# A change to a kernel

A Trainium2 kernel in Tile. Each change is traced through the code before it is run; then its result is given, and at the end why.

## The inputs

From the reference program:

~~~python
kernel_name = 'mk_macaron_d2_jaxref_r4_a1a2ec'
~~~

The reference program's inputs, by name, type and shape:

~~~text
L0_attn_x: float32 [8, 512, 256]
L0_attn_Wv: float32 [256, 256]
L0_attn_Wk: float32 [256, 256]
L0_attn_bk: float32 [256]
L0_attn_Wq: float32 [256, 256]
L0_attn_bq: float32 [256]
L0_attn_Wo: float32 [256, 256]
L0_ffn_w_gate: float32 [704, 256]
L0_ffn_w_up: float32 [704, 256]
L0_ffn_w_down: float32 [256, 704]
L1_attn_wq: float32 [256, 256]
L1_attn_aq: float32 [16, 256]
L1_attn_bq: float32 [256, 16]
L1_attn_wk: float32 [256, 256]
L1_attn_ak: float32 [16, 256]
L1_attn_bk: float32 [256, 16]
L1_attn_wv: float32 [256, 256]
L1_attn_av: float32 [16, 256]
L1_attn_bv: float32 [256, 16]
L1_attn_wo: float32 [256, 256]
L1_attn_ao: float32 [16, 256]
L1_attn_bo: float32 [256, 16]
L1_ffn_gamma_x: float32 [256]
L1_ffn_gamma_slot: float32 [256]
L1_ffn_slot_embeds: float32 [8, 128, 256]
L1_ffn_w1: float32 [256, 1024]
L1_ffn_w2: float32 [1024, 256]
~~~

## The kernel

This version passes the check below. Parts that the changes do not touch are left out, as marked.

~~~python
from contextlib import ExitStack
import numpy as np
import concourse.bacc as bacc
import concourse.bass as bass
import concourse.tile as tile
from concourse import mybir
from concourse._compat import with_exitstack
from concourse.bass_utils import run_bass_kernel_spmd
from concourse.masks import make_identity
FP = mybir.dt.float32
BF = mybir.dt.bfloat16
I32 = mybir.dt.int32
AF = mybir.ActivationFunctionType
ALU = mybir.AluOpType
AX = mybir.AxisListType
PSUM = bass.MemoryType.PSUM
P = 128
D = 256
KD = D // P
S = 512
NT = S // P
FF = 704
FH = FF // 2
NFC = (FF + P - 1) // P
HEADS = 16
HD = D // HEADS
HPT = P // HD
RANK = 16
SLOTS = 1024
NS = SLOTS // P
HID = 1024
NH = HID // P
DECAY = 0.99
LN_EPS = 1e-5
NORM_EPS = 1e-12
QBLK = 16
SHRINK = 1.0 - 2.0**-22
FLOOR = 1.2 * 2.0**22
STEEP = (2.0**22 / 5.7) ** 0.5
WIDE = 5
NARROW = 6
XBUFS = 4
HIDS = 2
SLACK = 0.3
SHARE = {"front": 1.0, "back": 0.9, "experts": 1.15}
BEHIND = 60.0
AFTER = 40.0
class Meter:
    LOADS = {AF.Exp: "exp", AF.Gelu: "gelu", AF.Silu: "silu", AF.Sigmoid: "sigmoid"}
    HOP = 0.12
    BYTES, LANDS = 220e3, 1.4
    RUN = 0.0036
    STRETCH = 3.413
    HOLE = 0.3
    def __init__(self, nc):
        self._nc = nc
        self.at = dict.fromkeys(("PE", "DVE", "ACT", "POOL", "SP"), 0.0)
        self._written, self._used = {}, {}
        self._table, self._mode = None, None
        self.end, self.last = 0.0, None
        self.moved = 0.0
        self.far = set()
        self.stretch, self.worked, self.full = self.STRETCH, 0.0, False
        self.banks = set()
        self.holds = {"DVE": [], "POOL": []}
        self.kept, self.fill = None, None
        self.tensor = _Engine(self, "PE", nc.tensor)
        self.vector = _Engine(self, "DVE", nc.vector)
        self.scalar = _Engine(self, "ACT", nc.scalar)
        self.gpsimd = _Engine(self, "POOL", nc.gpsimd)
        self.sync = _Engine(self, "SP", nc.sync)
    def used(self, t):
        return self._used.get(t.tensor.name, 0.0)
    def not_before(self, t, at):
        for k in self._pieces(t):
            self._used[k] = (None, at)
    def _pieces(self, x):
        if x.tensor.name in self.far:
            return [(x.tensor.name, 0)]
        pitch, free = x.ap[0][0], x.ap[1:]
        first = x.offset % pitch if pitch else x.offset
        last = first + sum(s * (n - 1) for s, n in free)
        return [(x.tensor.name, k) for k in range(first // 512, last // 512 + 1)]
    def begins(self, engine, aps):
        at = self.at[engine]
        for x in aps:
            if x is aps[0] and x.tensor.name in self.far:
                continue
            for k in self._pieces(x):
                who, t = self._written.get(k, (engine, 0.0))
                at = max(at, t if who == engine else t + self.HOP)
        for k in self._pieces(aps[0]) if aps[0].tensor.name not in self.far else ():
            who, t = self._used.get(k, (engine, 0.0))
            at = max(at, t if who == engine else t + self.HOP)
        return at
    def emit(self, engine, op, call, args, kwargs):
        aps = [x for x in (*args, *kwargs.values()) if isinstance(x, bass.AP)]
        if engine == "DVE" and self.fill:
            while self.begins(engine, aps) > self.at[engine] + self.HOLE and self.fill():
                pass
        at, cost = self.begins(engine, aps), self.cost(engine, op, args, kwargs, aps)
        if self.shares(engine, op, aps):
            other = self.holds["POOL" if engine == "DVE" else "DVE"]
            for a, b in sorted(other):
                if a < at + cost and at < b:
                    at = b
            other[:] = [x for x in other if x[1] > at - 20.0]
            self.holds[engine].append((at, at + cost))
        cost *= self.slow(at, cost) if engine == "PE" else 1.0
        at += cost
        self.at[engine] = self.end = at
# ... lines 112 to 124 left out
    def shares(self, engine, op, aps):
        if engine == "DVE":
            ins = sum(x.tensor.name not in self.banks for x in aps[1:])
            return ins > 1 or (op == "tensor_scalar" and self.banks.isdisjoint(x.tensor.name for x in aps))
        return engine == "POOL" and len(aps) > 1
    def slow(self, at, cost):
        while at >= self.stretch:
            if self.worked < 0.05 * self.STRETCH:
                self.full = False
            elif self.worked > 0.9 * self.STRETCH:
                self.full = True
            self.stretch, self.worked = self.stretch + self.STRETCH, 0.0
        times = 1.0 if self.full else 2.0
        self.worked += cost * times
        return times
    def flush(self):
        kept, self.kept = self.kept, None
        for x in kept or ():
            self.emit(*x)
    def cost(self, engine, op, args, kwargs, aps):
# ... lines 145 to 162 left out
        if engine == "ACT":
            func = self.LOADS.get(args[2] if op == "activation" else None)
            swap = 1.3 if func and func != self._table else 0.0
            self._table = func or self._table
            return swap + 0.17 + 0.85 * n
        if engine == "DVE":
            if op == "reciprocal":
                return 0.19 + 6.3 * n
            if op == "tensor_scalar" and "accum_out" not in kwargs and self.banks.isdisjoint(x.tensor.name for x in aps):
                return 0.19 + 0.53 * n
            return 0.19 + 1.04 * n
        return (1.0 if ALU.pow in (*args, *kwargs.values()) else 0.4) + 2.1 * n
class _Engine:
    def __init__(self, meter, name, engine):
        self._meter, self._name, self._engine = meter, name, engine
    def __getattr__(self, op):
        call = getattr(self._engine, op)
        def emit(*args, **kwargs):
            m = self._meter
            if self._name == "PE" and m.kept:
                m.flush()
                m.kept = []
            if self._name != "PE" and m.kept is not None:
                m.kept.append((self._name, op, call, args, kwargs))
            else:
                m.emit(self._name, op, call, args, kwargs)
        return emit
class Lane:
    def __init__(self, name):
        self.name = name
        self.units = []
        self.gen = None
        self.banks, self.needs, self.token = "", (), False
        self.later = []
        self.spent = 0.0
        self.places = [0, 1]
        self.slabs, self.narrow, self.held = None, NARROW, None
class Chain:
    def __init__(self, steps, needs=(), places=None, first=False):
        self.steps, self.needs, self.places = list(steps), needs, places
        self.place = None
        self.ready = 0.0
        self.first = first
@with_exitstack
def macaron(ctx: ExitStack, tc: tile.TileContext, a: dict, out: bass.AP):
    nc = Meter(tc.nc)
    B = out.shape[0]
    const = ctx.enter_context(tc.tile_pool(name="const", bufs=1))
    xres = ctx.enter_context(tc.tile_pool(name="xres", bufs=1))
    small = ctx.enter_context(tc.tile_pool(name="small", bufs=6))
    psum = ctx.enter_context(tc.tile_pool(name="psum", bufs=1, space=PSUM))
    slab = ctx.enter_context(tc.tile_pool(name="slab", bufs=1))
    dram = ctx.enter_context(tc.tile_pool(name="dram", bufs=1, space=bass.MemoryType.DRAM))
    ctx.enter_context(tc.manual_schedule())
    W = D + 1
    free = {"p": [(0.0, k) for k in range(3)], "o": [(0.0, k) for k in range(2)]}
    taken, kept = [], {}
    def take(kind, name, shape, keep=False):
        at, slot = free[kind].pop(0)
        t = psum.tile(shape, FP, tag=f"{kind}{slot}", name=name, bufs=1)
        nc.not_before(t, at)
        nc.banks.add(t.tensor.name)
        if keep:
            kept[name] = kind, slot, t
        else:
            taken.append((kind, slot, t))
        return t
    def pair(name):
        return take("p", name, [P, 2, 512])
    def one(name, keep=False):
        return take("o", name, [P, 512], keep)
    def drop(name):
        taken.append(kept.pop(name))
    def settle():
        for kind, slot, t in taken:
            free[kind].append((nc.used(t), slot))
            free[kind].sort()
        taken.clear()
    def wide(lane, name, *shape):
        return shaped(lane.slabs.tile([P, 1104], FP, tag=f"wide_{lane.name}", name=name, bufs=WIDE), shape)
    def narrow(lane, name, *shape):
        return shaped(lane.slabs.tile([P, 512], FP, tag=f"narrow_{lane.name}", name=name, bufs=lane.narrow), shape)
    def shaped(t, shape):
        n = int(np.prod(shape))
        if len(shape) == 1:
            return t[:, :n]
        if len(shape) == 2:
            return t[:, :n].rearrange("p (a b) -> p a b", b=shape[1])
        return t[:, :n].rearrange("p (a b c) -> p a b c", b=shape[1], c=shape[2])
    xs = {}
    def load_x(b):
        xs[b] = xres.tile([P, NT, D], FP, tag="x", name=f"x{b}", bufs=XBUFS)
        nc.sync.dma_start(out=xs[b], in_=a["L0_attn_x"][b].rearrange("(c p) d -> p c d", p=P))
    def store_x(b):
        nc.sync.dma_start(out=out[b].rearrange("(c p) d -> p c d", p=P), in_=xs.pop(b))
    def weight(name, shape, src, pool=const):
        t = pool.tile(shape, FP, tag=name, name=name)
        nc.sync.dma_start(out=t, in_=src)
        return t
    def rows(src):
        return src.rearrange("(c p) d -> p c d", p=P)
    ident = const.tile([P, P], FP, tag="ident", name="ident")
    make_identity(tc.nc, ident)
    identb = const.tile([P, P], BF, tag="identb", name="identb")
    nc.vector.tensor_copy(identb, ident)
    causalb = const.tile([P, 2, P], BF, tag="causalb", name="causalb")
    causalT = const.tile([P, P], FP, tag="causalT", name="causalT")
    for t, pattern, cm in ((causalb, [[0, 2], [-1, P]], 1), (causalT, [[1, P]], -1)):
        nc.gpsimd.memset(t, 0.0)
        nc.gpsimd.affine_select(
            out=t, in_=t, pattern=pattern, compare_op=ALU.is_ge, fill=-1e30, base=0, channel_multiplier=cm
        )
    neghalf = const.tile([P, NS], FP, tag="neghalf", name="neghalf")
    nc.gpsimd.memset(neghalf, -0.5)
    nmx = []
    for u in range(2):
        t = const.tile([P, NT, P], FP, tag=f"nmx{u}", name=f"nmx{u}")
        nc.gpsimd.memset(t, 0.0)
        nmx.append(t)
    def power(src, n, name):
        r = small.tile([P, NS], FP, tag="power", name=name)
        nc.gpsimd.tensor_tensor(out=r[:, :n], in0=src, in1=neghalf[:, :n], op=ALU.pow)
        return r[:, :n]
    ys, numbers = {}, []
    def normalise(lane, b, tiles, unit):
        mixes = unit == "dispatch"
        ys.setdefault(b, {})
        numbers.append(b)
        nm = f"{unit[:3]}_{b}_{len(numbers)}"
        if mixes and not ys[b]:
            ys[b]["all"] = wide(lane, f"y_{nm}", NT, W)
            nc.gpsimd.memset(ys[b]["all"][:, :, D:], 1.0)
        for t in tiles:
            if mixes:
                ys[b][t] = ys[b]["all"][:, t, :D]
            elif unit == "ffn":
                y = narrow(lane, f"y_{nm}_{t}", 2, D)
                ys[b][t], ys[b]["room", t] = y[:, 0, :], y[:, 1, :]
            elif t % 2 == 0:
                y = narrow(lane, f"y_{nm}_{t}", 2, D)
                ys[b][t], ys[b][t + 1] = y[:, 0, :], y[:, 1, :]
        n = len(tiles)
        st = small.tile([P, NT, 6], FP, tag="st", name=f"st_{nm}")
        mv = small.tile([P, NT, 2], FP, tag="mv", name=f"mv_{nm}")
        cs = small.tile([P, NT], FP, tag="cs", name=f"cs_{nm}")
        scale = []
        def moments():
            for k, t in enumerate(tiles):
                nc.vector.bn_stats(out=st[:, k, :], in_=xs[b][:, t, :])
                nc.vector.bn_aggr(out=mv[:, k, :], in_=st[:, k, :])
            nc.vector.tensor_scalar(cs[:, :n], mv[:, :n, 1], LN_EPS, None, ALU.add)
            scale.append(power(cs[:, :n], n, f"rstd_{nm}"))
        def norm():
            rstd = scale.pop()
            nsq = small.tile([P, NT], FP, tag="nsq", name=f"nsq_{nm}")[:, :n]
            nc.vector.tensor_tensor(nsq, rstd, rstd, ALU.mult)
            nc.vector.tensor_tensor(nsq, nsq, mv[:, :n, 1], ALU.mult)
            nc.vector.tensor_scalar(nsq, nsq, float(D), NORM_EPS**2, ALU.mult, ALU.max)
            rn = power(nsq, n, f"rn_{nm}")
            c = small.tile([P, NT], FP, tag="c", name=f"c_{nm}")[:, :n]
            nc.vector.scalar_tensor_tensor(c, rstd, float(D) ** 0.5, rn, ALU.mult, ALU.mult)
            scale.append(c)
        def rows_of_tile(k, t, y):
            nc.vector.tensor_scalar(
                y, xs[b][:, t, :], mv[:, k, 0:1], scale[0][:, k : k + 1], ALU.subtract, ALU.mult
            )
        steps = [(None, moments)] + [(None, norm)] * mixes
        for k, t in enumerate(tiles):
            ys[b].setdefault("tokens", []).append(("y", nm, t))
            steps.append((("y", nm, t), lambda k=k, t=t, y=ys[b][t]: rows_of_tile(k, t, y)))
        lane.later.append(Chain(steps))
    def enter(lane, b, unit):
        yield "", (), None
        for t in range(0, NT, 2):
            normalise(lane, b, (t, t + 1), unit)
    def columns(lane, src, name):
        ps = pair(f"tr_{name}")
        for c in range(NT):
            for d in range(KD):
                nc.tensor.transpose(ps[:, d, c * P : (c + 1) * P], src[c][:, d * P : (d + 1) * P], ident)
        dst = wide(lane, f"yT_{name}", KD, S)
        nc.scalar.copy(dst, ps)
        return dst
    def quantise_steps(v, room, n, name, tiles):
        v3 = v.rearrange("p (n k) -> p n k", k=QBLK)
        big = room.bitcast(BF)
        t = {}
        def largest():
            t["scale"], t["rec"] = tiles(n, name)
            nc.vector.tensor_reduce(t["scale"], v3, AX.X, ALU.max, apply_absolute_value=True)
        def scales():
            nc.vector.tensor_scalar(t["scale"], t["scale"], -1.0 / 6.0, -1e-12, ALU.mult, ALU.min)
            nc.vector.reciprocal(t["rec"], t["scale"])
            nc.vector.tensor_scalar(t["rec"], t["rec"], -SHRINK, None, ALU.mult)
        def times(kind):
            nc.vector.tensor_tensor(v3, v3, t[kind].unsqueeze(2).to_broadcast([P, n, QBLK]), ALU.mult)
        def rounded(op):
            nc.vector.scalar_tensor_tensor(v, big, FLOOR, v, ALU.add, op)
        return [
            largest,
            scales,
            lambda: times("rec"),
            lambda: nc.scalar.activation(big, v, AF.Square, scale=STEEP),
            lambda: rounded(ALU.add),
            lambda: rounded(ALU.subtract),
            lambda: times("scale"),
        ]
    def run(steps):
        for step in steps:
            step()
    BLK = 32
    NB = P // BLK
    def sent(step):
        step.sent = True
        return step
    def through_hbm(turn, dst, n, name):
        t = {}
        def away():
            turn()
            t["d"] = d = dram.tile([P, NB, n], FP, tag=f"d{n}", name=f"d_{name}", bufs=6)
            nc.far.add(d.tensor.name)
            z = dst().rearrange("p (b n) -> p b n", b=NB)
            to = d.rearrange("(b i) a n -> i b a n", b=NB)
            for k in range(NB):
                nc.sync.dma_start(out=to[:, :, k, :], in_=z[BLK * k : BLK * (k + 1)])
        def back():
            nc.sync.dma_start(out=dst(), in_=t["d"].rearrange("p a n -> p (a n)"))
        return [away, sent(back)]
    def blocks(dst, src):
        nc.vector.transpose(dst, src)
    few = const.tile([P, BLK], FP, tag="few", name="few")
    nc.gpsimd.memset(few, 0.0)
    def spread_later(lane, fill_few, n, rows, needs, token, name):
        t = {}
        def away():
            z = small.tile([P, BLK], FP, tag="z", name=f"z_{name}", bufs=2)
            fill_few()
            nc.vector.transpose(z, few)
            t["d"] = d = dram.tile([n, P], FP, tag=f"row{n}", name=f"row_{name}", bufs=6)
            nc.far.add(d.tensor.name)
            for k in range(NB):
                nc.sync.dma_start(out=d[:, BLK * k : BLK * (k + 1)], in_=z[BLK * k : BLK * k + n, :])
        def back():
            row = t["d"].rearrange("(o n) p -> o (n p)", o=1)
            nc.sync.dma_start(out=rows(), in_=row.to_broadcast([P, n * P]))
        lane.later.append(Chain([(None, away), (token, sent(back))], needs, first=True))
    def quantise_later(lane, v, room, n, name, token, needs=()):
        def tiles(n, name):
            return [
                lane.held.tile([P, n], FP, tag=f"{kind}{n}_{lane.name}_{chain.place}", name=f"{kind}_{name}", bufs=1)
                for kind in ("scale", "rec")
            ]
        steps = quantise_steps(v, room, n, name, tiles)
        chain = Chain([(None, step) for step in steps[:-1]] + [(token, steps[-1])], needs, lane.places)
        lane.later.append(chain)
    def project(dst, yT, w, o):
        for d in range(KD):
            nc.tensor.matmul(dst, w[:, d, o * P : (o + 1) * P], yT[:, d, :], start=(d == 0), stop=(d == KD - 1))
    def project_tokens(dst, yT, w, tiles=range(NT)):
        for t in tiles:
            for d in range(KD):
                nc.tensor.matmul(
                    dst[:, t // 2, (t % 2) * D : (t % 2 + 1) * D],
                    yT[:, d, t * P : (t + 1) * P],
                    w[:, d, :],
                    start=(d == 0),
                    stop=(d == KD - 1),
                )
    def tokens(ps):
        return ps.rearrange("p u (c d) -> p (u c) d", c=2)
    w_in = const.tile([P, KD, 2 * FF], FP, tag="w_in", name="w_in")
    w_dn = const.tile([P, NFC, D], FP, tag="w_dn", name="w_dn")
    seT = const.tile([P, KD, SLOTS], FP, tag="seT", name="seT")
    w1g = const.tile([P, KD, HID], FP, tag="w1g", name="w1g")
    Wvo = const.tile([P, KD, D], FP, tag="Wvo", name="Wvo")
    dec = const.tile([P, S], FP, tag="dec", name="dec")
    half = const.tile([P, 2], FP, tag="half", name="half")
    mark = const.tile([P, 2], FP, tag="mark", name="mark")
    unmark = const.tile([P, 2], FP, tag="unmark", name="unmark")
    lora = {n: const.tile([P, KD, D], FP, tag=f"eff{n}", name=f"eff{n}") for n in "qkvo"}
    wt = {}
    def ffn_weights(prep):
        nw = 2 * FF // P
        full, rest = FF // P, FF % P
        gu = prep.tile([P, nw, D], FP, tag="gu", name="gu")
# ... lines 448 to 454 left out
        def room_of(n, name):
            return prep.tile([P, NT * D // 2], FP, tag="e", name=f"e_{name}", bufs=2)[:, : n // 2]
        def in_prep(n, name):
            return [prep.tile([P, n], FP, tag=f"{kind}{n}", name=f"{kind}_{name}") for kind in ("scale", "rec")]
# ... lines 459 to 469 left out
    def other_weights(lane, prep):
        nc.gpsimd.memset(w_dn[FF % P :, NFC - 1, :], 0.0)
        dn = prep.tile([P, KD, FF], FP, tag="dn", name="dn")
        nc.sync.dma_start(out=dn, in_=rows(a["L0_ffn_w_down"]))
        for d in range(KD):
            e = prep.tile([P, FF // 2], FP, tag=f"e{d}", name=f"e_dn_{d}")
# ... lines 476 to 498 left out
        WvT = prep.tile([P, KD, D], FP, tag="WvT", name="WvT")
        ps = one("tr_wv")
# ... lines 501 to 506 left out
        decls = prep.tile([P, NT - 1], FP, tag="decls", name="decls")
# ... lines 508 to 514 left out
        ps = one("wvo")
# ... lines 516 to 551 left out
        gxs = prep.tile([P, KD], FP, tag="gxs", name="gxs")
# ... lines 553 to 555 left out
        ss = prep.tile([P, NS], FP, tag="ss", name="ss")
        sq = prep.tile([P, KD, D], FP, tag="WvT", name="sq")[:, 0, :]
# ... lines 558 to 575 left out
        nm = f"f{tag}_{b}"
        y = ys.pop(b)
        yTs, hs, hTs = {}, {}, {}
        def rows_quantised(t):
            needs = [k for k in y["tokens"] if k[2] == t]
            quantise_later(lane, y[t], y["room", t][:, : D // 2], D // QBLK, f"x_{nm}_{t}", ("x", nm, t), needs)
        def rows_turned(t):
            ps = one(f"tr_{nm}_{t}")
            for d in range(KD):
                nc.tensor.transpose(ps[:, d * P : (d + 1) * P], y[t][:, d * P : (d + 1) * P], ident)
            yTs[t] = y["room", t].rearrange("p (d t) -> p d t", d=KD)
            nc.scalar.copy(yTs[t], ps[:, : KD * P].rearrange("p (d t) -> p d t", d=KD))
# ... lines 588 to 606 left out
        def hidden_turned(t):
            h = hs.pop(t).rearrange("p u n -> p (u n)")
            ps = pair(f"hTp_{nm}_{t}")
            for f in range(NFC):
                nc.tensor.transpose(ps[:, f // 4, (f % 4) * P : (f % 4 + 1) * P], h[:, f * P : (f + 1) * P], ident)
            hTs[t] = hT = wide(lane, f"hT_{nm}_{t}", NFC, P)
            nc.scalar.copy(hT, ps.rearrange("p u (c t) -> p (u c) t", c=4)[:, :NFC, :])
        def down(t):
            hT = hTs.pop(t)
            ps = one(f"dn_{nm}_{t}")
            for f in range(NFC):
                nc.tensor.matmul(ps[:, :D], hT[:, f, :], w_dn[:, f, :], start=(f == 0), stop=(f == NFC - 1))
            xv = xs[b][:, t, :]
            nc.vector.scalar_tensor_tensor(xv, ps[:, :D], 0.5, xv, ALU.mult, ALU.add)
            if after:
                normalise(lane, b, (t,), after)
# ... lines 623 to 640 left out
        nm = f"r_{b}"
        y = ys.pop(b)
        yield "p", tuple(y["tokens"]), ("yT", nm)
        yT = columns(lane, y, nm)
# ... lines 645 to 654 left out
        ps = pair(f"v_{nm}")
# ... lines 656 to 696 left out
    NQ = 4
    QS = SLOTS // NQ
    begun, slotted, drained, mixed = [], set(), set(), set()
    held = {}
    def dispatch(lane, b, tag, ep):
        nm = f"m{tag}_{b}"
# ... lines 703 to 705 left out
        yT = columns(lane, y, nm)
        lg = ep[f"lg{begun.index((b, tag)) % 2}"].tile([P, NS, S], FP, tag="lg", name=f"lg_{nm}")
        smax = small.tile([P, NS], FP, tag="smax", name=f"smax_{nm}", bufs=2)
        sums = small.tile([P, NS], FP, tag="sums", name=f"sums_{nm}", bufs=2)
        most = small.tile([P, NT], FP, tag="most", name=f"most_{nm}", bufs=2)
        eds, later, rb = {}, {}, {}
        def weights(h):
            def one_tile(j):
                jj = j % NT
                if jj == 0:
                    for g in range(2):
                        eds[h, g] = wide(lane, f"ed_{nm}_{h}_{g}", 2 * S)
                e = narrow(lane, f"e_{nm}_{j}", S)
                nc.scalar.activation(
                    e, lg[:, j, :], AF.Exp, bias=smax[:, j : j + 1], accum_out=sums[:, j : j + 1]
                )
                later[j] = e
            def turn(j):
                e = later.pop(j)
                for g in range(2):
                    v = eds[h, g].rearrange("p (b i n j) -> p n i b j", b=NB, i=2, n=NT)
                    blocks(v[:, j % NT], e[:, g * 2 * P : (g + 1) * 2 * P].rearrange("p (i b t) -> p i b t", i=2, b=NB))
            steps = []
            for j in range(h * NT, (h + 1) * NT):
                steps += [(None, lambda j=j: one_tile(j)), (None, lambda j=j: turn(j))]
            ways = [through_hbm(lambda: None, lambda g=g: eds[h, g], 2 * NT * BLK, f"ed_{nm}_{h}_{g}") for g in range(2)]
            last = steps.pop()[1]
            def all_away():
                last()
                for w in ways:
                    w[0]()
            steps.append((("away", nm, h), all_away))
            needs = (("lt", nm, 2 * h), ("lt", nm, 2 * h + 1))
            lane.later.append(Chain(steps, needs, first=True))
            for g in range(2):
                lane.later.append(Chain([(("ed", nm, h, g), ways[g][1])], (("away", nm, h),)))
            def room():
                if h not in rb:
                    rb[h] = narrow(lane, f"rb_{nm}_{h}", S)
                return rb[h]
            def over():
                nc.vector.reciprocal(few[:, :NT], sums[:, h * NT : (h + 1) * NT])
            spread_later(lane, over, NT, room, (("away", nm, h),), ("rb", nm, h), f"rb_{nm}_{h}")
        for h in range(2):
            for g in (2 * h, 2 * h + 1):
                yield "p", (("yT", nm),), ("lt", nm, g)
                ps = pair(f"lt_{nm}_{g}")
                for c in range(2):
                    project(ps[:, c, :], yT, seT, 2 * g + c)
                for c in range(2):
                    j = 2 * g + c
# ... lines 757 to 764 left out
        def highest(j):
            if j == 1:
                top.append(narrow(lane, f"top_{nm}", S))
            nc.vector.tensor_tensor(top[0], lg[:, 0, :] if j == 1 else top[0], lg[:, j, :], ALU.max)
        lane.later.append(
            Chain(
                [(("top", nm) if j == NS - 1 else None, lambda j=j: highest(j)) for j in range(1, NS)],
                (("lt", nm, 1), ("lt", nm, 3)),
            )
        )
        yield "o", (("top", nm),), ("most", nm)
        ps = one(f"nm_{nm}")
        for i in range(NT):
            nc.tensor.transpose(ps[:, i * P : (i + 1) * P], top[0][:, i * P : (i + 1) * P], ident)
        nc.vector.tensor_reduce(
            most, ps.rearrange("p (i n) -> p i n", i=NT), AX.X, ALU.max, negate=True
        )
        tms = []
        def room_tm():
            if not tms:
                tms.append(narrow(lane, f"tm_{nm}", S))
            return tms[0]
        def mosts():
            nc.vector.tensor_copy(few[:, :NT], most)
        spread_later(lane, mosts, NT, room_tm, (("most", nm),), ("nm", nm), f"nm_{nm}")
        def less(j):
            hs = lg[:, j : j + 2, :]
            nc.vector.tensor_tensor(hs, hs, tms[0].unsqueeze(1).to_broadcast([P, 2, S]), ALU.add)
        def combine(j):
            hs = lg[:, j : j + 2, :]
            nc.scalar.activation(hs, hs, AF.Exp)
        lane.later.append(
            Chain(
                [(None, lambda j=j: less(j)) for j in range(0, NS, 2)]
                + [(("cw", nm) if j == NS - 2 else None, lambda j=j: combine(j)) for j in range(0, NS, 2)],
                (("nm", nm), ("away", nm, 0), ("away", nm, 1)),
            )
        )
        slTs = {}
        def slots(h, d):
            ps = one(f"sl_{nm}_{h}_{d}")
            for i in range(NT):
                nc.tensor.matmul(
                    ps,
                    y["all"][:, i, d * P : (d + 1) * P],
                    eds[h, i // 2].rearrange("p (a i n j) -> p i n a j", a=NB, i=2, n=NT)[:, i % 2],
                    start=(i == 0),
                    stop=(i == NT - 1),
                )
            if d == 0:
                slTs[h] = ep["slT"].tile([P, KD, S], FP, tag="slT", name=f"slT_{nm}_{h}", bufs=2)
            nc.vector.tensor_tensor(slTs[h][:, d, :], ps, rb[h], ALU.mult)
        while begun.index((b, tag)) and begun[begun.index((b, tag)) - 1] not in drained:
            yield None, (), None
        for h in range(2):
# ... lines 820 to 822 left out
        held[b, tag] = slTs, lg
        slotted.add((b, tag))
    def experts(lane, b, tag, ep):
        nm = f"e{tag}_{b}"
        slTs, lg = held.pop((b, tag))
        proc = ep["proc"].tile([P, NS, W], FP, tag="proc", name=f"proc_{nm}")
        nc.gpsimd.memset(proc[:, :, D:], 2.0)
        for q in range(NQ):
            hids = []
            for m in range(NH // 4):
                yield "p", tuple(("slT", b, tag, q // 2, d) for d in range(KD)), ("h", nm, q, m)
                ps = pair(f"h_{nm}_{q}_{m}")
                for c in range(4):
# ... lines 836 to 843 left out
                hid = ep["hid"].tile([P, 4, QS], FP, tag="hid", name=f"hid_{nm}_{q}_{m}", bufs=HIDS)
                nc.scalar.activation(hid, ps.rearrange("p u (c n) -> p (u c) n", c=2), AF.Gelu)
                hids.append(hid)
            if q == NQ - 1:
                drained.add((b, tag))
            yield "o", (("h", nm, q, 0), ("h", nm, q, 1)), ("p", nm, q)
            ps = one(f"p_{nm}_{q}")
            for n in range(NH):
                for c in range(2):
                    nc.tensor.matmul(
                        ps[:, c * D : (c + 1) * D],
                        hids[n // 4][:, n % 4, c * P : (c + 1) * P],
                        wt["2"][:, n, :],
                        start=(n == 0 and c == 0),
                        stop=(n == NH - 1 and c == 1),
                    )
            nc.scalar.copy(proc[:, 2 * q : 2 * q + 2, :D], ps.rearrange("p (c d) -> p c d", c=2))
        for i in range(NT):
            yield "o", tuple(("p", nm, q) for q in range(NQ)) + (("cw", f"m{tag}_{b}"),), None
            po = one(f"mo_{nm}_{i}")
            for j in range(NS):
                nc.tensor.matmul(
                    po[:, :W], lg[:, j, i * P : (i + 1) * P], proc[:, j, :], start=(j == 0), stop=(j == NS - 1)
                )
            rs = small.tile([P, 1], FP, tag="rsc", name=f"rs_{nm}_{i}")
            nc.vector.reciprocal(rs, po[:, D:W])
            xv = xs[b][:, i, :]
            nc.vector.scalar_tensor_tensor(xv, po[:, :D], rs, xv, ALU.mult, ALU.add)
        mixed.add((b, tag))
        if tag == 2:
            store_x(b)
    NG = HPT // 2
    VW = HD + 1
    def attention(lane, b, after):
        nm = f"a_{b}"
        y = ys.pop(b)
        va = wide(lane, f"va_{nm}", NT * HEADS * VW + 16)
        nc.gpsimd.memset(va, 1.0)
        yield "p", tuple(y["tokens"]), ("yT", nm)
        yT = columns(lane, y, nm)
        qv, kv = {}, {}
        def qk(o):
            ps = pair(f"qk_{nm}_{o}")
            project(ps[:, 0, :], yT, lora["q"], o)
            project(ps[:, 1, :], yT, lora["k"], o)
            for u in range(2):
                q_ = narrow(lane, f"qv_{nm}_{o}_{u}", S)
                k_ = narrow(lane, f"kv_{nm}_{o}_{u}", S)
                nc.scalar.activation(k_, ps[:, 1, :], AF.Identity, scale=unmark[:, u : u + 1], bias=mark[:, u : u + 1])
                nc.vector.tensor_scalar(q_, ps[:, 0, :], half[:, u : u + 1], None, ALU.mult)
                qv[2 * o + u], kv[2 * o + u] = q_, k_
        yield "p", (("yT", nm),), ("qk", nm, 0)
        qk(0)
        yield "p", (("yT", nm),), ("v", nm)
        ps = pair(f"v_{nm}")
        project_tokens(ps, yT, lora["v"])
        for u in range(2):
            for c in range(2):
                nc.scalar.copy(
                    va[:, (2 * u + c) * HEADS * VW : (2 * u + c + 1) * HEADS * VW].rearrange("p (h e) -> p h e", e=VW)[
                        :, :, :HD
                    ],
                    ps[:, u, c * D : (c + 1) * D].rearrange("p (h e) -> p h e", e=HD),
                )
        cx = wide(lane, f"cx_{nm}", NT, D)
        def rows_of(r):
            return slice(32 * r, 32 * (r + 1))
        by_query = (((0, 0), (2, P)), ((3, 0),), ((1, 0),))
        by_key = (((0, 0),), ((1, 0), (3, S - P)), ((2, 0),))
        NK = len(by_key)
        def four(name, lhs, rhs, parts, mask, between=lambda: None):
            ps = [pair(f"{name}_{g}") for g in range(2)]
            bank = [ps[r // 2][:, r % 2, :] for r in range(NG)]
            for k, (ls, rs, to, _) in enumerate(parts):
                for r in range(NG):
                    nc.tensor.matmul(
                        bank[r][:, to], lhs[rows_of(r), ls], rhs[rows_of(r), rs], start=(k == 0), stop=mask is None and k == len(parts) - 1
                    )
            between()
            if mask is None:
                return ps
            first, n = parts[0][3], len(parts)
            for r in range(NG):
                if n == 1:
                    at, m = bank[r][:, first : first + P], mask[:, 0, :]
                else:
                    step = (parts[1][3] - first) // P
                    at, m = bank[r].rearrange("p (c k) -> p c k", k=P)[:, first // P :: step, :], mask
                nc.tensor.matmul(at, identb, m, start=False, stop=True)
            return ps
        def masked(ps, starts, by):
            for c in starts:
                own = ps[:, :, c : c + P]
                nc.vector.tensor_tensor(own, own, by.unsqueeze(1).to_broadcast([P, 2, P]), ALU.add)
        def largest(n, k):
            u = n % 2
            parts = []
            for i, c in by_query[k]:
                w = (i + 1) * P
                parts.append((slice(i * P, w), slice(0, w), slice(c, c + w), c + w - P))
            ps = four(f"s_{nm}_{n}_{k}", qv[n], kv[n], parts, causalb)
            for g in range(2):
                for i, c in by_query[k]:
                    cols = nmx[u][:, i, :].rearrange("p (r f) -> p r f", f=32)
                    nc.vector.tensor_reduce(
                        cols[:, 2 * g : 2 * g + 2, HD * (1 - u)],
                        ps[g][:, :, c : c + (i + 1) * P],
                        AX.X,
                        ALU.max,
                        negate=True,
                    )
        def lower(n):
            ps = one(f"mx_{nm}_{n}")
            for i in range(NT):
                nc.tensor.transpose(ps[:, i * P : (i + 1) * P], nmx[n % 2][:, i, :], ident)
            nc.vector.tensor_tensor(qv[n], qv[n], ps, ALU.add)
        def weights(n, k, between=lambda: None):
            parts, end = [], 0
            for j, c in by_key[k]:
                end = c + S - j * P
                parts.append((slice(j * P, (j + 1) * P), slice(j * P, S), slice(c, end), c))
            return four(f"st_{nm}_{n}_{k}", kv[n], qv[n], parts, None, between), end
        def exponentials(n, k, ps, end):
            pT = []
            for g in range(2):
                t = wide(lane, f"pT_{nm}_{n}_{k}_{g}", 2, S)
                masked(ps[g], [c for _, c in by_key[k]], causalT)
                nc.scalar.activation(t[:, :, :end], ps[g][:, :, :end], AF.Exp)
                pT.append(t)
            return pT
        def values(n, k, pc, pT):
            o, u = divmod(n, 2)
            for j, c in by_key[k]:
                for r in range(NG):
                    at = (j * HEADS + o * HPT + 2 * r + u) * VW
                    nc.tensor.matmul(
                        pc[rows_of(r), j * P :],
                        va[:, at : at + 32],
                        pT[r // 2][:, r % 2, c : c + S - j * P],
                        start=(j == 0),
                        stop=(k == NK - 1),
                    )
        def tokens_again(n, ctxT):
            o, u = divmod(n, 2)
            ps = one(f"ct_{nm}_{n}")
            for i in range(NT):
                nc.tensor.transpose(ps[:, i * P : (i + 1) * P], ctxT[:, i * P : (i + 1) * P], ident)
            p4 = ps.rearrange("p (i r f) -> p i r f", i=NT, f=32)
            rs = small.tile([P, NT, NG], FP, tag="rs16", name=f"rs_{nm}_{n}")
            nc.vector.reciprocal(rs, p4[:, :, :, HD])
            for i in range(NT):
                nc.vector.tensor_tensor(
                    cx[:, i, o * P : (o + 1) * P].rearrange("p (r v e) -> p v r e", v=2, e=HD)[:, u],
                    p4[:, i, :, :HD],
                    rs[:, i, :].unsqueeze(2).to_broadcast([P, NG, HD]),
                    ALU.mult,
                )
        N = 2 * KD
        for k in range(NK):
            yield "pp", (("qk", nm, 0),), ("s", nm, 0, k)
            largest(0, k)
        yield "o", tuple(("s", nm, 0, k) for k in range(NK)), ("q", nm, 0)
        lower(0)
        ctxT = None
        for n in range(N):
            if ctxT is not None:
                yield "o", (("ctx", nm, n - 1),), ("cx", nm, n - 1)
                tokens_again(n - 1, ctxT)
            for k in range(NK):
                if k == 0:
                    yield "ppo", (("q", nm, n), ("v", nm)), ("st", nm, n, k)
                    ps, end = weights(n, k)
                    pc = one(f"c_{nm}_{n}", keep=True)
                else:
                    yield "pp", (("q", nm, n), ("st", nm, n, k - 1)), ("st", nm, n, k)
                    ps, end = weights(n, k, lambda: values(n, k - 1, pc, pT))
                pT = exponentials(n, k, ps, end)
                if n == 1 and k == 0:
                    yield "p", (("yT", nm),), ("qk", nm, 1)
                    qk(1)
                if n + 1 < N:
                    yield "pp", (("qk", nm, (n + 1) // 2),), ("s", nm, n + 1, k)
                    largest(n + 1, k)
            yield "", (("st", nm, n, NK - 1), ("v", nm)), ("ctx", nm, n)
            values(n, NK - 1, pc, pT)
            ctxT = narrow(lane, f"ctx_{nm}_{n}", S)
            nc.scalar.copy(ctxT, pc)
            drop(f"c_{nm}_{n}")
            if n + 1 < N:
                yield "o", tuple(("s", nm, n + 1, k) for k in range(NK)), ("q", nm, n + 1)
                lower(n + 1)
        yield "o", (("ctx", nm, N - 1),), ("cx", nm, N - 1)
        tokens_again(N - 1, ctxT)
        yield "p", tuple(("cx", nm, n) for n in range(N)), ("cxT", nm)
        cxT = columns(lane, [cx[:, t, :] for t in range(NT)], f"cx_{nm}")
        for g in range(NT // 2):
            yield "o", (("cxT", nm),), None
            ps = one(f"o_{nm}_{g}")
            for t in (2 * g, 2 * g + 1):
                for d in range(KD):
                    nc.tensor.matmul(
                        ps[:, (t % 2) * D : (t % 2 + 1) * D],
                        cxT[:, d, t * P : (t + 1) * P],
                        lora["o"][:, d, :],
                        start=(d == 0),
                        stop=(d == KD - 1),
                    )
            xv = xs[b][:, 2 * g : 2 * g + 2, :]
            nc.vector.tensor_tensor(xv, xv, ps.rearrange("p (c d) -> p c d", c=2), ALU.add)
            normalise(lane, b, (2 * g, 2 * g + 1), after)
    done = {}
    def go(lane, chain):
        if chain.places is not None and chain.place is None:
            chain.place = chain.places.pop(0)
        token, step = chain.steps.pop(0)
        step()
        chain.ready = nc.end + (nc.HOP if nc.last != "DVE" else 0.0)
        if token:
            done[token] = nc.end
        if not chain.steps:
            lane.later.remove(chain)
            if chain.places is not None:
                chain.places.append(chain.place)
    def is_sent(chain):
        return getattr(chain.steps[0][1], "sent", False)
    def since(chain):
        if any(t not in done for t in chain.needs):
            return None
        return max([chain.ready] + [done[t] for t in chain.needs])
    def put_off(by):
        found = []
        for lane in lanes:
            for chain in sorted(lane.later, key=lambda c: not c.first):
                free_place = chain.places is None or chain.place is not None or chain.places
                at = since(chain)
                if not is_sent(chain) and at is not None and at <= by and free_place:
                    found.append((lane, chain))
                    break
        return min(found, key=lambda x: (not x[1].first, x[0].spent), default=None)
    def to_send():
        found = [
            (since(chain), n, lane, chain)
            for n, lane in enumerate(lanes)
            for chain in lane.later
            if is_sent(chain) and since(chain) is not None
        ]
        return min(found, key=lambda x: x[:2], default=(float("inf"), 0, None, None))
    def fill():
        found = put_off(nc.at["DVE"])
        if found:
            nc.fill = None
            go(*found)
            nc.fill = fill
        return bool(found)
    def advance(lane):
        while True:
            if lane.gen is None:
                if not lane.units or not lane.units[0][0]():
                    return False
                lane.gen = lane.units.pop(0)[1](lane)
            if lane.token is not False:
                return True
            nxt = next(lane.gen, None)
            if nxt is None:
                lane.gen = None
                continue
            lane.banks, lane.needs, token = nxt
            if lane.banks is None:
                return False
            lane.token = token
            return True
    def begins(lane):
        at = 0.0
        for kind in "po":
# ... lines 1118 to 1120 left out
            if n:
                at = max(at, free[kind][n - 1][0])
        for t in lane.needs:
            if t not in done:
                return None
            at = max(at, done[t])
        return at + nc.HOP
    def emit(lane):
        busy = nc.at["PE"]
        token, lane.token = lane.token, False
        late, lane.later, nc.kept = lane.later, [], []
        nxt = next(lane.gen, None)
        late, lane.later = lane.later, late
        nc.fill = fill
        nc.flush()
        nc.fill = None
        lane.later += late
        if token:
            done[token] = nc.end
# ... lines 1140 to 1143 left out
        else:
            lane.banks, lane.needs, lane.token = nxt
            if lane.banks is None:
                lane.token = False
    def drive(until=lambda: False):
        while not until():
            live = [lane for lane in lanes if advance(lane)]
            if not live and not any(lane.later for lane in lanes):
                break
            least = min((lane.spent for lane in live), default=0.0)
# ... lines 1154 to 1168 left out
            if ready:
                emit(min(ready, key=lambda lane: lane.spent))
                continue
            first = min((when[lane.name] for lane in able), default=float("inf"))
            soonest = min(
                (since(c) for lane in lanes for c in lane.later if not is_sent(c) and since(c) is not None),
# ... lines 1175 to 1185 left out
    def always():
        return True
    def loading(b):
        def unit(lane):
            yield "", (), None
            load_x(b)
        return unit
    def front(b):
        return [
            (always, lambda lane: enter(lane, b, "ffn")),
            (always, lambda lane: ffn(lane, b, 0, "retention")),
            (always, lambda lane: retention(lane, b, "ffn")),
            (always, lambda lane: ffn(lane, b, 2, "dispatch")),
            (room_to_mix, lambda lane: dispatch(lane, b, 1, ep)),
        ]
    def back(b):
        return [
            (lambda: (b, 1) in mixed, lambda lane: enter(lane, b, "attention")),
            (always, lambda lane: attention(lane, b, "dispatch")),
            (room_to_mix, lambda lane: dispatch(lane, b, 2, ep)),
        ]
    def room_to_mix():
        return len(begun) < len(mixed) + 2 and f"lg{len(begun) % 2}" in ep
    ep = {}
    lanes = [Lane(name) for name in SHARE]
    for lane, b in zip(lanes, range(2)):
        lane.slabs, lane.held = slab, small
        lane.units = front(b)
    lanes[1].spent = BEHIND
    with tc.tile_pool(name="prep", bufs=1) as prep:
# ... lines 1216 to 1219 left out
    ep["lg0"] = ep["slT"] = ctx.enter_context(tc.tile_pool(name="mix", bufs=1))
    with tc.tile_pool(name="early", bufs=1) as early:
# ... lines 1222 to 1229 left out
    ep["lg1"] = ep["hid"] = ep["proc"] = ctx.enter_context(tc.tile_pool(name="experts", bufs=1))
# ... lines 1231 to 1242 left out
_TRANSPOSED = [f"L1_attn_{m}{n}" for m in "wb" for n in "qkvo"]
def _constants():
    t = np.arange(P, dtype=np.float64)
    ahead = t[None, :] - t[:, None]
    own = np.arange(P)[:, None] // HD == np.arange(HPT)[None, :]
    return {
        "decay_T": np.where(ahead >= 0, DECAY ** np.maximum(ahead, 0), 0.0),
        "decay_first": np.broadcast_to(DECAY**t, (P, P)),
        "decay_last": (DECAY ** (P - 1 - t) * DECAY)[:, None],
        "head_mask": np.where(own, HD**-0.5, 0.0),
    }
def kernel(**inputs):
# ... lines 1255 to 1261 left out
    args = {
        name: nc.dram_tensor(f"in_{name}", v.shape, mybir.dt.from_np(v.dtype), kind="ExternalInput").ap()
        for name, v in arrays.items()
    }
    out = nc.dram_tensor("out_0", inputs["L0_attn_x"].shape, FP, kind="ExternalOutput").ap()
# ... lines 1267 to 1271 left out
~~~

## The check

Each version is built for the chip and then run in the instruction-level simulator with its race detector on. The run must end, and the outputs must be finite and agree with the reference within bounds. A version can fail by a data race, a semaphore race, a deadlock, NaN or inf, wrong values, a read of memory that it has not written, or a refusal by the build. The simulator fills memory that was never written with NaN and refuses most reads of bytes that still belong to an earlier tile. Tile gives a tile its slot at its first write; tiles of one tag take their slots in the order in which the code first writes them, while other ready work may be reordered; a deadlock over slots is found when the kernel is built.

## Change 1, to the kernel above

~~~diff
--- before.py
+++ after.py
@@ -38,7 +38,7 @@
 FLOOR = 1.2 * 2.0**22
 STEEP = (2.0**22 / 5.7) ** 0.5
 WIDE = 5
-NARROW = 6
+NARROW = 7
 XBUFS = 4
 HIDS = 2
 SLACK = 0.3
@@ -274,11 +274,6 @@
         )
     neghalf = const.tile([P, NS], FP, tag="neghalf", name="neghalf")
     nc.gpsimd.memset(neghalf, -0.5)
-    nmx = []
-    for u in range(2):
-        t = const.tile([P, NT, P], FP, tag=f"nmx{u}", name=f"nmx{u}")
-        nc.gpsimd.memset(t, 0.0)
-        nmx.append(t)
     def power(src, n, name):
         r = small.tile([P, NS], FP, tag="power", name=name)
         nc.gpsimd.tensor_tensor(out=r[:, :n], in0=src, in1=neghalf[:, :n], op=ALU.pow)
@@ -881,7 +876,7 @@
         nc.gpsimd.memset(va, 1.0)
         yield "p", tuple(y["tokens"]), ("yT", nm)
         yT = columns(lane, y, nm)
-        qv, kv = {}, {}
+        qv, kv, nmx = {}, {}, {}
         def qk(o):
             ps = pair(f"qk_{nm}_{o}")
             project(ps[:, 0, :], yT, lora["q"], o)
@@ -936,27 +931,38 @@
                 own = ps[:, :, c : c + P]
                 nc.vector.tensor_tensor(own, own, by.unsqueeze(1).to_broadcast([P, 2, P]), ALU.add)
         def largest(n, k):
-            u = n % 2
             parts = []
+            if k == 0:
+                nmx[n] = small.tile([P, BLK], FP, tag="nmx", name=f"nmx_{nm}_{n}")
+                nc.gpsimd.memset(nmx[n], 0.0)
             for i, c in by_query[k]:
                 w = (i + 1) * P
                 parts.append((slice(i * P, w), slice(0, w), slice(c, c + w), c + w - P))
             ps = four(f"s_{nm}_{n}_{k}", qv[n], kv[n], parts, causalb)
             for g in range(2):
                 for i, c in by_query[k]:
-                    cols = nmx[u][:, i, :].rearrange("p (r f) -> p r f", f=32)
                     nc.vector.tensor_reduce(
-                        cols[:, 2 * g : 2 * g + 2, HD * (1 - u)],
+                        nmx[n][:, : NG * NT].rearrange("p (r i) -> p r i", i=NT)[:, 2 * g : 2 * g + 2, i],
                         ps[g][:, :, c : c + (i + 1) * P],
                         AX.X,
                         ALU.max,
                         negate=True,
                     )
         def lower(n):
-            ps = one(f"mx_{nm}_{n}")
-            for i in range(NT):
-                nc.tensor.transpose(ps[:, i * P : (i + 1) * P], nmx[n % 2][:, i, :], ident)
-            nc.vector.tensor_tensor(qv[n], qv[n], ps, ALU.add)
+            t = {}
+            def away():
+                z = small.tile([P, BLK], FP, tag="z", name=f"z_mx_{nm}_{n}", bufs=2)
+                nc.vector.transpose(z, nmx.pop(n))
+                t["d"] = d = dram.tile([NG * NT, P], FP, tag="rows", name=f"mx_{nm}_{n}", bufs=6)
+                nc.far.add(d.tensor.name)
+                for k in range(NB):
+                    nc.sync.dma_start(out=d[:, BLK * k : BLK * (k + 1)], in_=z[BLK * k : BLK * k + NG * NT, :])
+            def back():
+                nc.sync.dma_start(
+                    out=qv[n][HD * (1 - n % 2) :: 32, :], in_=t["d"].rearrange("(r i) p -> r (i p)", i=NT)
+                )
+            needs = tuple(("s", nm, n, k) for k in range(NK))
+            lane.later.append(Chain([(None, away), (("q", nm, n), sent(back))], needs, first=True))
         def weights(n, k, between=lambda: None):
             parts, end = [], 0
             for j, c in by_key[k]:
@@ -1002,8 +1008,9 @@
         for k in range(NK):
             yield "pp", (("qk", nm, 0),), ("s", nm, 0, k)
             largest(0, k)
-        yield "o", tuple(("s", nm, 0, k) for k in range(NK)), ("q", nm, 0)
         lower(0)
+        yield "pp", (("qk", nm, 0),), ("s", nm, 1, 0)
+        largest(1, 0)
         ctxT = None
         for n in range(N):
             if ctxT is not None:
@@ -1018,20 +1025,22 @@
                     yield "pp", (("q", nm, n), ("st", nm, n, k - 1)), ("st", nm, n, k)
                     ps, end = weights(n, k, lambda: values(n, k - 1, pc, pT))
                 pT = exponentials(n, k, ps, end)
-                if n == 1 and k == 0:
-                    yield "p", (("yT", nm),), ("qk", nm, 1)
-                    qk(1)
-                if n + 1 < N:
-                    yield "pp", (("qk", nm, (n + 1) // 2),), ("s", nm, n + 1, k)
-                    largest(n + 1, k)
+                m, l = n + 1 + (k + 1) // NK, (k + 1) % NK
+                if m < N and (n or l):
+                    yield "pp", (("qk", nm, m // 2),), ("s", nm, m, l)
+                    largest(m, l)
+                    if l == NK - 1:
+                        lower(m)
             yield "", (("st", nm, n, NK - 1), ("v", nm)), ("ctx", nm, n)
             values(n, NK - 1, pc, pT)
             ctxT = narrow(lane, f"ctx_{nm}_{n}", S)
             nc.scalar.copy(ctxT, pc)
             drop(f"c_{nm}_{n}")
-            if n + 1 < N:
-                yield "o", tuple(("s", nm, n + 1, k) for k in range(NK)), ("q", nm, n + 1)
-                lower(n + 1)
+            if n == 0:
+                yield "p", (("yT", nm),), ("qk", nm, 1)
+                qk(1)
+                yield "pp", (("qk", nm, 1),), ("s", nm, 2, 0)
+                largest(2, 0)
         yield "o", (("ctx", nm, N - 1),), ("cx", nm, N - 1)
         tokens_again(N - 1, ctxT)
         yield "p", tuple(("cx", nm, n) for n in range(N)), ("cxT", nm)
~~~

### Trace

1. Hunks in order.
   - `NARROW` 6 to 7: slots of tags `narrow_<lane>`, 512 fp32 (2 KiB) each.
   - The `nmx` constants (two `[P, NT, P]`, 2 KiB each) and their memsets go.
   - `nmx` becomes a dict local to `attention`.
   - `largest` makes a `[P, 32]` tile per head group, tag `nmx` in `small` (6 bufs), and writes columns `r*NT + i`.
   - `lower` no longer transposes on PE into an "o" bank and adds. It now queues a chain: DVE transpose to `z`, four DMAs to DRAM tag `rows`, one DMA into four partitions of `qv[n]`.
   - `largest(1, 0)` moves before the loop; in the loop the maxima run one step further ahead; `qk(1)` moves to the end of trip n = 0, followed by `largest(2, 0)`.

2. Narrow slots: can seven hold? `qk(0)` writes qv0, kv0, qv1, kv1: four. After trip 0 comes `ctxT = narrow(...)`, the fifth. Then `qk(1)` writes four more. By then kv0 and qv0 have had their last reader, `weights(0, 2)`, emitted earlier on PE. Live are qv1, kv1, ctxT0 plus four new ones: exactly 7. With 6 the fourth new tile would wait on ctxT0, whose reader `tokens_again(0)` comes later, so the bump is likely needed. After n = 1: ctx0 is released by `tokens_again(0)`, leaving qv1, kv1, qv2, kv2, qv3, kv3 plus ctxT1: 7, and nothing in it waits on later code. After n = 2 it is fewer. The attention rows `y`, also narrow, end at `columns`. `lane.narrow = NARROW` in `Lane.__init__` gives the 7; whether an omitted line in the driver overrides it is not visible.

3. Wide slots: va, yT and two pT during n = 0. `cx` is first written by `tokens_again(0)` in n = 1, after yT's last reader `qk(1)`. The former peak of va, cx, yT and two pT no longer occurs. Pressure falls.

4. Space: 4096 bytes leave `const`. If the two lanes that were given `slab` use narrow tags, 2 x 2048 = 4096 bytes arrive, plus 6 x 128 = 768 for `nmx`. Net growth is about 768 bytes per partition; the full total cannot be formed from the printed lines.

5. Is each maximum taken exactly once? Before the loop: n = 0, k = 0..2, `lower(0)`, then (1, 0). Trip n = 0: k = 0 gives m = 1, l = 1; k = 1 gives (1, 2) and `lower(1)`; k = 2 gives (2, 0) with n = l = 0, skipped by `(n or l)` and done after `qk(1)`. Trip 1: (2, 1), (2, 2) with `lower(2)`, then (3, 0). Trip 2: (3, 1), (3, 2) with `lower(3)`, then m = 4, stopped by `m < N`. Trip 3: m = 4 and 5, stopped. All twelve occur once, and qv2 exists before (2, 0).

6. Does every byte read by the DVE transpose exist? `nc.gpsimd.memset(nmx[n], 0.0)` runs at k = 0 over all 32 columns, on SBUF, legal for GpSimd. `tensor_reduce` fills columns r*4 + i: `by_query` covers i = 0, 2 (k = 0), 3 (k = 1) and 1 (k = 2), and g covers r = 0..3. The input `[P, 2, w]` reduces to `[P, 2]`, the slice `[:, 2g:2g+2, i]`. The bank order `ps[r // 2][:, r % 2, :]` matches r. In `emit` the memset sits in `nc.kept` and is flushed ahead of the first matmul, so order holds.

7. Does the layout come out right? DVE transposes 32x32 blocks: z[32k + c, t] = nmx[32k + t, c]. The DMAs place z[32k : 32k+16, :] into d[:, 32k : 32k+32], so d[r*4 + i, p] is the negated maximum of query i*128 + p for row group r. `"(r i) p -> r (i p)"` makes `[4, 512]`. The target `qv[n][HD * (1 - n % 2) :: 32, :]` is partitions 16, 48, 80, 112 for even n and 0, 32, 64, 96 for odd n: also `[4, 512]`. The old code put the value at column 32r + HD*(1-u), which a transpose turned into that same partition. The location agrees.

8. Does overwriting differ from adding? Formerly qv row + (-max). The scale `half[:, u : u + 1]` appears to zero the other head's rows; its fill is in an omitted part. If a residue c were there, `largest` would have met it through the `mark` row of kv, and the new row would shift all scores of that query by one constant, which softmax cancels, numerator and ones column alike. The result stays right either way.

9. Is a partition step of 32 legal? A compute engine must step exactly one row in dim 0, as the Trainium skill's SBUF page says, but this access is a DMA. For DMAs the skill's DMA page warns against partition steps in *later* dims; here the partition walk is dim 0 alone and the later dim is a contiguous 512. Four partitions give at most k = 4 engines; the increment still reaches 16. DMA touches only SBUF and DRAM, no PSUM. The question closes.

10. Is the DRAM round trip ordered? The skill's DMA page says two DMAs on one queue are not ordered, so `back` needs the completion of all four writes. `d` is a tile from the `dram` pool; reads after writes on it get semaphores from the dependency tracking, as do the write of `qv[n]` after the `largest` matmuls and its read by `weights`. No manual semaphores exist to collide.

11. Can program order go wrong? `back` must be emitted before `weights(n, 0)`, else the read would take unshifted q. That segment yields `(("q", nm, n), ("v", nm))`, and the token belongs to `sent(back)`. `away` needs all ("s", nm, n, k); `lower` queues it inside the last largest's segment, but `emit` parks new chains in `late` and adds them after the flush, and `since` returns None until the token is in `done`. `nmx.pop(n)` therefore sees a complete tile. Later trips (k = 1, 2) need ("q", nm, n) too.

12. Can the lane wait for ever? `away` is not sent, so `put_off` can take it; it has `places=None`. `back` is picked by `to_send`. Parts of `drive` are left out, but dispatch's ("rb") and ("nm") chains have the same two-step shape. Slots: at most n+1 and n+2 of `nmx` are open per lane against 6 bufs; `z` tiles (2) end with DMAs already emitted in the same step. No wait points to later code.

13. Does the meter mislead? For the stepped AP, `pitch` is 32 rows, so `_pieces` names piece 16 (even n) or 0. This alters estimated times, and with them the order in which `drive` picks what to emit, never the data dependencies; `done` uses `nc.end`.

14. PSUM: removing `lower`'s "o" bank frees one; `largest` and `qk(1)` get their own yields "pp" and "p", and `pc` is dropped in the segment before `qk(1)`. Three pair slots cover each segment.

15. Weighing: the riskiest access is the strided DMA into `qv[n]`; ("q", nm, n) and tile tracking order it on both sides. The narrow count fits at exactly 7. The remaining doubts are an unseen `lane.narrow` override and the unsummed space. No failure follows from the printed lines, so the forecast is a pass.

Verdict before the run: it passes the check (chance of passing: 82 in 100).

### Result

The version passed the check. It also gave the right result on a Trainium2 chip.

## Why change 1 passed

A near version deadlocked:

~~~text
DeadlockException: Deadlock detected!
Tile kv_a_0_1_1_3379 (needed by I-3396, InstActivation from kernel.py::124) is waiting for a slot of tag 'narrow_back' of pool 'slab' (bufs=6); all of that tag's slots are held by kv_a_0_0_0_3090, kv_a_0_0_1_3092, kv_a_0_1_0_3377, qv_a_0_0_0_3089, qv_a_0_0_1_3091, qv_a_0_1_0_3376.
If the tiles on a line above must be live at the same time, raise bufs= for their tag or give some of them another tag.
  line 1274, in kernel: with tile.TileContext(nc) as tc:
~~~

From that version to this one:

~~~diff
--- before.py
+++ after.py
@@ -39,5 +39,5 @@
 STEEP = (2.0**22 / 5.7) ** 0.5
 WIDE = 5
-NARROW = 6
+NARROW = 7
 XBUFS = 4
 HIDS = 2
@@ -1026,9 +1026,6 @@
                     ps, end = weights(n, k, lambda: values(n, k - 1, pc, pT))
                 pT = exponentials(n, k, ps, end)
-                if n == 0 and k == 1:
-                    yield "p", (("yT", nm),), ("qk", nm, 1)
-                    qk(1)
                 m, l = n + 1 + (k + 1) // NK, (k + 1) % NK
-                if m < N:
+                if m < N and (n or l):
                     yield "pp", (("qk", nm, m // 2),), ("s", nm, m, l)
                     largest(m, l)
@@ -1040,4 +1037,9 @@
             nc.scalar.copy(ctxT, pc)
             drop(f"c_{nm}_{n}")
+            if n == 0:
+                yield "p", (("yT", nm),), ("qk", nm, 1)
+                qk(1)
+                yield "pp", (("qk", nm, 1),), ("s", nm, 2, 0)
+                largest(2, 0)
         yield "o", (("ctx", nm, N - 1),), ("cx", nm, N - 1)
         tokens_again(N - 1, ctxT)
~~~

The easiest place to break was the narrow tag at `qk(1)`, which adds four tiles while the first group's four may still be live. The near version ran `qk(1)` under `if n == 0 and k == 1:`, ahead of `weights(0, 2)`, which still reads `qv[0]` and `kv[0]`. Those two, plus `qv[1]` and `kv[1]`, keep four slots, and four new tiles make eight.

The message shows this. All six slots of `narrow_back` are held: the four tiles of group 0, then `kv_a_0_1_0` and `qv_a_0_1_0`. `kv_a_0_1_1` waits, needed by an activation, which is the `k_` write in `qk`. Seven slots in that place would still leave `qv_a_0_1_1` without one (not run).

The passing version puts `qk(1)` after `values(n, NK - 1, pc, pT)`, so every reader of head group 0's two tiles is already emitted. Left are `qv[1]`, `kv[1]` and the new `ctxT`, and four more make seven, which `NARROW = 7` covers. With six, `qv_a_0_1_1` would wait on `ctxT`, whose reader `tokens_again(0)` is emitted later; a deadlock there is likely (not run).

The guard `(n or l)` follows from the move: `largest(2, 0)` needs `qv[2]`, so it goes behind `qk(1)`. The rule, that a slot comes at the first write and in code order within a tag, is the checker's stated one; the message fits it.

The trace in hindsight. The forecast was right. Step 2 decided it: it placed `weights(0, 2)` ahead of `qk(1)`, counted "exactly 7", and named the fourth new tile as the one that six slots would block. The recount agrees at `qk(1)`. Step 2's 7 after n = 1 is too high by the same measure: it keeps `qv[1]` and `kv[1]`, whose last reader `weights(1, 2)` is emitted before that `ctxT` is written, so 5 remain there, and 3 after n = 2. The overcount errs on the safe side and leaves the verdict as it was.

Step 2's possible `lane.narrow` override, step 4's space total and step 12's reliance on the partly printed `drive` rested on left-out lines; so did step 8's fill of `half`. The pass settles that the space fits, the build finds no slot cycle and the values agree. The chip's result is reported separately, and it too was right.

To carry over. When a change moves an allocating step such as `qk(1)` within a software-pipelined loop, count the tag's tiles whose last reader is emitted later than that point, add the new ones, and compare with `bufs`; raising the count and moving the step may both be needed.
